# A change to a kernel

A Trainium2 kernel in raw Bass for eight cores. Each change is traced through the code before it is run; then its result is given, and at the end why.

## The inputs

From the reference program:

~~~python
kernel_name = 'mk_decoder_preln_d1_seqx_r8_0b6122'
~~~

The reference program's inputs, by name, type and shape, before any split over the cores:

~~~text
x: float32 [4, 256, 128]
ctx_1024: float32 [4, 1601, 128]
L0_attn_P_q: float32 [16, 128, 64]
L0_attn_P_k: float32 [16, 128, 64]
L0_attn_P_v: float32 [16, 128, 64]
L0_attn_P_o: float32 [16, 128, 64]
L0_xattn_Wq: float32 [128, 1024]
L0_xattn_bq: float32 [1024]
L0_xattn_Wk: float32 [128, 1024]
L0_xattn_bk: float32 [1024]
L0_xattn_Wv: float32 [128, 1024]
L0_xattn_bv: float32 [1024]
L0_xattn_Wo: float32 [1024, 128]
L0_xattn_bo: float32 [128]
L0_xattn_ln_gamma: float32 [128]
L0_xattn_ln_beta: float32 [128]
L0_ffn_w_gate: int32 [384, 128]
L0_ffn_w_up: int32 [384, 128]
L0_ffn_w_down: int32 [128, 384]
~~~

## The kernel

This version passes the check below. Parts that the changes do not touch are left out, as marked.

~~~python
from contextlib import ExitStack
import concourse.bass as bass
from concourse import mybir
ALU = mybir.AluOpType
ACT = mybir.ActivationFunctionType
AX = mybir.AxisListType
F32 = mybir.dt.float32
F32R = mybir.dt.float32r
BF16 = mybir.dt.bfloat16
I32 = mybir.dt.int32
EPS = 1e-5
MASKED = -1e30
CORES = 8
P = 128
def decoder_layer(nc, x, mask, ctx_t, ctx_k, pq, pk, pv, po, wq, bq_t, wk_t, bk_t, wv_t, bv_t, wo, bo, gamma, beta,
                  w_gate_t, w_up_t, w_down_t, out):
    SQ, D = x.shape
    SK = ctx_t.shape[1]
    HV = pv.shape[1]
    DK = 64
    H = HV // DK
    NP = H // 2
    KT = -(-SK // P)
    KL = SK - (KT - 1) * P
    FT = KT - 1
    SKP = SK + SK % 2
    BANK = 512
    CUTS = (0, BANK, 2 * BANK, 2 * BANK + (SK - 2 * BANK) // 4 * 2, SK)
    CH = len(CUTS) - 1
    HID = w_gate_t.shape[1]
    HT = HID // P
    TEMP = 1.0 / float(DK) ** 0.5
    SHARP = float(DK) ** 0.5
    GROUPS = H // 4
    with ExitStack() as ctx:
        def sb(name, shape, dt=F32):
            return ctx.enter_context(nc.sbuf_tensor(name, shape, dt))
        def pb(name, shape):
            return ctx.enter_context(nc.psum_tensor(name, shape, F32))
        def sem(name):
            return ctx.enter_context(nc.semaphore(name))
        w_pq, w_pk, w_pv = sb("w_pq", [P, HV]), sb("w_pk", [P, HV]), sb("w_pv", [P, HV])
        w_po = sb("w_po", [P, NP, D])
        w_wq = sb("w_wq", [P, HV])
        w_wk = sb("w_wk", [P, NP, D])
        w_wv = sb("w_wv", [P, NP, D])
        w_wo = sb("w_wo", [P, NP, D])
        bq_c, bk_c, bv_c = sb("bq_c", [P, NP]), sb("bk_c", [P, NP]), sb("bv_c", [P, NP])
# ... lines 49 to 52 left out
        ctx_raw = sb("ctx_raw", [P, SKP])
        keys_raw = sb("keys_raw", [P, KT, D])
        ident = sb("ident", [P, P])
# ... lines 56 to 59 left out
        bk_heads, bq_heads = sb("bk_heads", [P, NP, 2]), sb("bq_heads", [P, 2])
# ... lines 61 to 63 left out
        w_vo = sb("w_vo", [P, H, D])
        gate_w, up_w = sb("gate_w", [P, HID]), sb("up_w", [P, HID])
        down_w = sb("down_w", [P, HT, D])
        ctx_hi, ctx_lo = sb("ctx_hi", [P, SKP], F32R), sb("ctx_lo", [P, SKP], F32R)
        keys_hi, keys_lo = sb("keys_hi", [P, KT, D], F32R), sb("keys_lo", [P, KT, D], F32R)
        x_in = sb("x_in", [P, 2, D])
# ... lines 70 to 80 left out
        head_ones = sb("head_ones", [P, 2])
        qs = sb("qs", [P, NP, P])
        q_c = sb("q_c", [P, NP, P])
        qf_hi, qf_lo = sb("qf_hi", [P, H, P], F32R), sb("qf_lo", [P, H, P], F32R)
        t_bk, t_bk8 = sb("t_bk", [P, H]), sb("t_bk8", [P, H])
        mx, mx3, nb, ebias = sb("mx", [P, H, CH]), sb("mx3", [P, H]), sb("nb", [P, H]), sb("ebias", [P, H])
        spare = sb("spare", [P, 1])
        sums, sum1, rsum = sb("sums", [P, H, CH]), sb("sum1", [P, H]), sb("rsum", [P, H])
# ... lines 89 to 95 stand in the diff
        o_self_t = probs[:, 1, 0:HV].rearrange("p (c n) -> p c n", c=NP)
        ps_s = pb("ps_s", [P, 4, 512])
        ps_t = [pb("ps_t0", [P, 512]), pb("ps_t1", [P, 512])]
        ps_zy = pb("ps_zy", [P, 2, 512])
        ps_z, ps_y = ps_zy[:, 0, :], ps_zy[:, 1, :]
        x_got, mask_got = sem("x_got"), sem("mask_got")
        pq_got, pk_got, pv_got, po_got = sem("pq_got"), sem("pk_got"), sem("pv_got"), sem("po_got")
        wq_got, wk_got, wv_got, wo_got = sem("wq_got"), sem("wk_got"), sem("wv_got"), sem("wo_got")
        ctx_got, keys_got = sem("ctx_got"), sem("keys_got")
        bias_got, rows_got, ffn_got = sem("bias_got"), sem("rows_got"), sem("ffn_got")
# ... lines 106 to 112 stand in the diff
        var_done, rstd_done = sem("var_done"), sem("rstd_done")
        xn0_done, xt0_mm, warm_done, xt0_dve = sem("xn0_done"), sem("xt0_mm"), sem("warm_done"), sem("xt0_dve")
        xn_done, xt_mm, xt_cp = sem("xn_done"), sem("xt_mm"), sem("xt_cp")
        qs_mm, ks_mm, qs_done, ks_done = sem("qs_mm"), sem("ks_mm"), sem("qs_done"), sem("ks_done")
# ... lines 117 to 124 stand in the diff
        g1_done = sem("g1_done")
        t_mm, t_done = sem("t_mm"), sem("t_done")
        qf_mm, qfhi_done, qflo_done = sem("qf_mm"), sem("qfhi_done"), sem("qflo_done")
        s_mm, ebias_done, exp_done = sem("s_mm"), sem("ebias_done"), sem("exp_done")
        pt_mm, pthi_done, ptlo_done = sem("pt_mm"), sem("pthi_done"), sem("ptlo_done")
        av_mm, z_cp, zlast_cp, y_mm, y_added = (sem(n) for n in ("av_mm", "z_cp", "zlast_cp", "y_mm", "y_added"))
# ... lines 131 to 136 stand in the diff
        QF_PARTS = [(0, 0, 1), (1, 0, 1), (0, 1, 3), (1, 1, 3), (0, 4, 4), (1, 4, 4)]
        def qf_bank(part):
            return ps_t[part][:, :] if part < 2 else ps_zy[:, part % 2, :]
        def qf_part(part):
            a, p0, n = QF_PARTS[part]
            src = qf_bank(part)[:, 0:n * P].rearrange("p (c n) -> p c n", n=P)
            heads = slice(2 * p0 + a, 2 * (p0 + n - 1) + a + 1, 2)
            return src, qf_hi[:, heads, :], qf_lo[:, heads, :]
        def qf_parts_for(h):
            return max(i + 1 for i, (a, p0, n) in enumerate(QF_PARTS) if a == h % 2 and p0 <= h // 2 < p0 + n)
        def logit_bank(g):
# ... lines 148 to 155 stand in the diff
        def vo_bank(n, a):
            return (ps_s[:, a, :], ps_zy[:, a, :])[n]
        def y_last(a):
# ... lines 159 to 168 stand in the diff
        def group_tiles(g):
            return range(4 * g, min(4 * g + 4, KT))
        def tile_keys(i):
            return P if i < FT else KL
        def turned_group(u, g):
            j, a, n = u // 2, u % 2, tile_keys(4 * g)
            tiles = slice(group_tiles(g).start, group_tiles(g).stop)
# ... lines 176 to 180 left out
        def _(sp):
            def load(s, dst, src):
                sp.dma_start(dst, src).then_inc(s, 16)
            load(x_got, x_in[:, :, :], x.rearrange("(t p) d -> p t d", p=P))
# ... lines 185 to 195 stand in the diff
            load(wo_got, w_wo[:, :, :], wo.rearrange("(c p) d -> p c d", p=P))
            load(wk_got, w_wk[:, :, :], wk_t)
            load(keys_got, keys_raw[:, 0:FT, :], ctx_k[0:FT * P].rearrange("(i p) d -> p i d", p=P))
            load(keys_got, keys_raw[0:KL, FT, :], ctx_k[FT * P:SK])
            load(rows_got, bo_row[:, :], bo.partition_broadcast(P))
# ... lines 201 to 209 left out
        def _(pool):
            steps = [0]
            def then(ins):
                steps[0] += 1
                ins.then_inc(pool_step, 1)
                pool.wait_ge(pool_step, steps[0])
# ... lines 216 to 224 left out
            pool.tensor_copy(ident_b[:, :], ident[:, :]).then_inc(identb_done, 1)
# ... lines 226 to 228 left out
            pool.memset(head_ones[DK:P, 1:2], 1.0).then_inc(ones_done, 1)
            pool.wait_ge(ones_done, 1)
            then(pool.memset(bk_heads[:, :, :], 0.0))
            then(pool.memset(bq_heads[:, :], 0.0))
            pool.memset(ctx_raw[:, SK:SKP], 0.0).then_inc(pad_done, 1)
            pool.wait_ge(pad_done, 1)
            inverse_root(0, 2)
# ... lines 236 to 252 stand in the diff
                cols = slice(CUTS[k], CUTS[k + 1] if k < CH - 1 else SKP)
                pool.tensor_tensor(ctx_lo[:, cols], ctx_raw[:, cols], ctx_hi[:, cols].bitcast(F32),
                                   ALU.subtract).then_inc(ctx_split, 1)
                pool.wait_ge(ctx_split, k + 1)
            own_products(0)
            pool.wait_ge(ctxhi_done, 1)
            context_rest(0)
            context_rest(1)
# ... lines 261 to 266 stand in the diff
                pool.wait_ge(keyshi_done, k + 1)
                pool.tensor_tensor(keys_lo[0:rows, tiles, :], keys_raw[0:rows, tiles, :],
                                   keys_hi[0:rows, tiles, :].bitcast(F32), ALU.subtract).then_inc(keys_split, 1)
                pool.wait_ge(keys_split, k + 1)
            then(pool.memset(ones[:, :], 1.0))
            pool.wait_ge(wo_got, 16)
# ... lines 273 to 275 left out
            while half:
                ins = pool.tensor_tensor(bv_wo[:, 0:half, :], bv_wo[:, 0:half, :], bv_wo[:, half:2 * half, :], ALU.add)
# ... lines 278 to 281 left out
            pool.wait_ge(bv_done, 1)
            pool.wait_ge(ffn_got, 48)
            for k, (scaled, whole) in enumerate(((gate_w[:, :], gate_int[:, :]), (up_w[:, :], up_int[:, :]),
# ... lines 285 to 290 stand in the diff
        @block.tensor
        def _(pe):
            def fold_values(first, last):
                for p in range(first, last):
                    for a in range(2):
                        rows = slice(a * DK, (a + 1) * DK)
                        mm = pe.matmul(vo_bank(p // 4, a)[:, p % 4 * P:(p % 4 + 1) * P], w_wv[rows, p, :],
                                       w_wo[rows, p, :], start=True, stop=True)
                    mm.then_inc(fold_mm, 1)
# ... lines 300 to 306 left out
            def stay_warm(n, bank):
                for _k in range(n):
                    pe.matmul(bank[:, 0:P], warm[:, :], warm[:, :], start=True, stop=True)
# ... lines 310 to 319 left out
            def self_q(n):
                for p in range(4 * n, 4 * n + 4):
                    mm = pe.matmul(ps_t[n][:, (p % 4) * P:(p % 4 + 1) * P], w_pq[:, p * P:(p + 1) * P], xt0[:, 0:P],
                                   start=True, stop=True)
                mm.then_inc(qs_mm, 1)
            def self_k(n):
                for p in range(2 * n, 2 * n + 2):
                    dst, cols = ps_s[:, n, (p % 2) * SQ:(p % 2 + 1) * SQ], slice(p * P, (p + 1) * P)
                    mm = pe.matmul(dst, w_pk[:, cols], xt0[:, :], start=True, stop=True)
                mm.then_inc(ks_mm, 1)
            def logits(g):
                banks = logit_bank(g)
                for j in range(2):
                    p = 2 * g + j
                    for a in range(2):
                        rows = slice(a * DK, (a + 1) * DK)
                        mm = pe.matmul(banks[:, a, j, :], qs[rows, p, :], ks[rows, p, :], start=False, stop=(j == 1))
                        if j == 1:
                            mm.then_inc(logit_mm, 1)
            def masks(g):
                for a in range(2):
                    mask_logits(logit_bank(g)[:, a])
            def diagonal(k):
# ... lines 343 to 349 stand in the diff
                pe.wait_ge(qs_done, n + 1)
                pe.matmul(ps_t[n][:, :], xt0[:, 0:P], w_pv[:, n * BANK:(n + 1) * BANK], start=True,
                          stop=True).then_inc(vs_mm, 1)
# ... lines 353 to 413 stand in the diff
            pe.wait_ge(bk_done, 1)
            for a in range(2):
# ... lines 416 to 443 stand in the diff
                                   start=True, stop=True)
                mm.then_inc(t_mm, 1)
            def scores(u, c):
# ... lines 447 to 459 stand in the diff
                pe.wait_ge(exp_done, CH * u + chunks_for(g))
                if TG * u + g >= 2:
                    pe.wait_ge(ptlo_done, TG * u + g - 1)
                for i in group_tiles(g):
                    n = tile_keys(i)
                    mm = pe.transpose(ps_t[g % 2][0:n, (i % 4) * P:(i % 4 + 1) * P], probs[:, u % 2, i * P:i * P + n],
                                      ident[:, :])
                mm.then_inc(pt_mm, 1)
            def context_sum(j, s, z, first, last):
# ... lines 469 to 472 left out
                return pe.matmul(z, c[0:n, i, :], pt[0:n, j % 2, i, :, :].rearrange("p a n -> p (a n)"),
                                 start=first, stop=last)
            def weigh(j, first, last):
# ... lines 476 to 483 stand in the diff
                if first < last == AV_STEPS:
                    pe.wait_ge(ptlo_done, TG * (2 * j + 2))
                for s in range(first, last):
                    mm = context_sum(j, s, ps_z[:, 0:2 * P], s == 0, s == AV_STEPS - 1)
                    if s == AV_STEPS - 1:
                        mm.then_inc(av_mm, 1)
            def project(j):
                pe.wait_ge(z_cp, j + 1)
                pe.wait_ge(vo_cp, 4)
                pe.wait_ge(y_added, j + 1)
                for a in range(2):
                    mm = pe.matmul(ps_y[:, a * P:(a + 1) * P], z_sb[:, j % 2, a, :], w_vo[:, 2 * j + a, :],
                                   start=True, stop=True)
                mm.then_inc(y_mm, 1)
            AV_STEPS = 3 * KT
# ... lines 499 to 520 stand in the diff
                    if j >= 0:
                        weigh(j, AV_CUTS[4 * (u % 2) + k], AV_CUTS[4 * (u % 2) + k + 1])
# ... lines 523 to 550 stand in the diff
                    some(2)
                    turn(u, 3)
                    some(3)
                else:
                    some(0)
                    turn(u, 0)
                    some(1)
# ... lines 558 to 560 left out
                    last = NP - 1
# ... lines 562 to 571 left out
                    for s in range(3 * FT, AV_STEPS):
                        mm = context_sum(last, s, z_last, False, s == AV_STEPS - 1)
# ... lines 574 to 599 left out
        def _(act):
            def copy_vo(first, last, a):
                bank = vo_bank(first // 4, a)
# ... lines 603 to 611 left out
            def exp_self(g, i):
                act.wait_ge(nmax_done, 2 * g + i // 2 + 1)
                logit = logit_bank(g)[:, i // 2, i % 2, :]
                act.activation(logit, logit, ACT.Exp, bias=nmx[:, 4 * g + i:4 * g + i + 1],
                               accum_out=sums_s[:, 4 * g + i:4 * g + i + 1]).then_inc(es_done, 1)
            def exp_diagonal(k):
                heads = slice(k * H // 2, (k + 1) * H // 2)
                act.wait_ge(gap_done, k + 1)
                act.activation(e_diag[:, heads], gap[:, heads], ACT.Exp).then_inc(ediag_done, 1)
            act.wait_ge(xt0_mm, 2)
# ... lines 622 to 642 stand in the diff
            def cross_bias(p, src):
                act.activation(q_c[:, p, :], src, ACT.Identity, bias=bq_c[:, p:p + 1]).then_inc(qc_act, 1)
            def round_queries(part):
                act.wait_ge(qf_mm, part + 1)
                src, hi, _lo = qf_part(part)
                if part < 2:
                    act.activation(hi, src, ACT.Identity, bias=kq_bias[:, part:part + 1]).then_inc(qfhi_done, 1)
                else:
                    act.activation(hi, src, ACT.Copy).then_inc(qfhi_done, 1)
            act.wait_ge(wqk_cp, 1)
            round_queries(0)
# ... lines 654 to 665 stand in the diff
                    if u >= 2:
                        act.wait_ge(pt_mm, TG * (u - 1))
                w = chunk_width(c)
                act.activation(probs[:, u % 2, CUTS[c]:CUTS[c + 1]], ps_s[:, c, 0:w], ACT.Exp,
                               bias=ebias[:, u:u + 1], scale=TEMP,
                               accum_out=sums[:, u, c:c + 1]).then_inc(exp_done, 1)
            def round_turned(u, g):
# ... lines 673 to 676 left out
                src, hi, _lo = turned_group(u, g)
                act.activation(hi, src, ACT.Copy).then_inc(pthi_done, 1)
            def copy_z(j):
                act.wait_ge(av_mm, j + 1)
                if j >= 2:
                    act.wait_ge(y_mm, j - 1)
# ... lines 683 to 689 stand in the diff
                    round_turned(u - 1, 3)
                if u % 2 == 0 and u >= 4:
                    copy_z(u // 2 - 2)
                exps(u, 2)
                round_turned(u, 0)
# ... lines 695 to 706 stand in the diff
            act.activation(spare[:, :], spare[:, :], ACT.Silu).then_inc(spare_done, 1)
            act.wait_ge(xt2_mm, 1)
            act.activation(xt2[:, :], ps_t[0][:, 0:P], ACT.Copy).then_inc(xt2_cp, 1)
            act.wait_ge(rstd3_done, 1)
            for c in range(HT):
                act.wait_ge(gate_mm, c + 1)
                act.activation(h_gate[:, c, :], ps_s[:, c, 0:P], ACT.Silu, scale=rstd3[:, 0:1]).then_inc(gate_done, 1)
            for c in range(HT - 1):
                act.wait_ge(ht_mm, c + 1)
                act.activation(h_t[:, c, :], ps_s[:, c, 0:P], ACT.Copy).then_inc(ht_cp, 1)
        @block.vector
        def _(dve):
# ... lines 719 to 723 left out
            def then(ins):
                dve.wait_ge(dve_step, mark(ins))
# ... lines 726 to 745 left out
            def keep_k(n):
                dve.wait_ge(ks_mm, n + 1)
                dve.tensor_copy(ks[:, 2 * n:2 * n + 2, :],
                                ps_s[:, n, :].rearrange("p (c n) -> p c n", n=SQ)).then_inc(ks_done, 1)
            def maxima_self(g, a):
                dve.wait_ge(logit_mm, 2 * g + a + 1)
                cols = slice(4 * g + 2 * a, 4 * g + 2 * a + 2)
                dve.tensor_reduce(nmx[:, cols], logit_bank(g)[:, a], AX.X, ALU.max, negate=True).then_inc(nmax_done, 1)
            def diagonal_gap(k):
                heads = slice(k * H // 2, (k + 1) * H // 2)
# ... lines 756 to 762 stand in the diff
                dve.wait_ge(es_done, heads.stop)
                inverted = mark(dve.reciprocal(rsum_s[:, heads], sums_s[:, heads]))
                dve.wait_ge(ediag_done, heads.start // 8 + 1)
                dve.wait_ge(dve_step, inverted)
                then(dve.tensor_tensor(w_diag[:, heads], e_diag[:, heads], rsum_s[:, heads], ALU.mult))
            def weigh_values(heads):
                n, first = heads.stop - heads.start, heads.start % 8 * DK
                dve.wait_ge(vs_mm, heads.start // 8 + 1)
                dve.tensor_tensor(o_self[:, heads.start * DK:heads.stop * DK].rearrange("p (h k) -> p h k", k=DK),
                                  ps_t[heads.start // 8][:, first:first + n * DK].rearrange("p (h k) -> p h k", k=DK),
                                  w_diag[:, heads].unsqueeze(2).broadcast_to([P, n, DK]), ALU.mult).then_inc(os_done, 1)
            def copy_turned(n, first, last):
                dve.wait_ge(ot_mm, n)
                dve.tensor_copy(o_self_t[:, first:last, :],
# ... lines 777 to 813 stand in the diff
            rest_summed = []
            def centre_rest():
                dve.wait_ge(dve_step, rest_summed[0])
                then(dve.bn_stats(xb_stats[:, :], xb[:, :]))
# ... lines 818 to 831 left out
            def query_rest(part):
                src, hi, lo = qf_part(part)
                dve.wait_ge(qfhi_done, part + 1)
                if part < 2:
                    dve.scalar_tensor_tensor(out=lo, in0=src, scalar=kq_bias[:, part:part + 1], in1=hi.bitcast(F32),
                                             op0=ALU.add, op1=ALU.subtract).then_inc(qflo_done, 1)
                else:
                    dve.tensor_tensor(lo, src, hi.bitcast(F32), ALU.subtract).then_inc(qflo_done, 1)
            def copy_share(k, first, last, bank):
                dve.wait_ge(t_mm, k + 1)
                heads = slice(2 * first, 2 * last)
                share = bank[:, 0:2 * (last - first)]
                dve.tensor_copy(t_bk[:, heads], share)
                dve.tensor_scalar(t_bk8[:, heads], share, TEMP, None, ALU.mult).then_inc(t_done, 1)
            def maximum(u, c):
                dve.wait_ge(s_mm, CH * u + (FIRST_ORDER.index(c) if u == 0 else c) + 1)
                return dve.tensor_reduce(mx[:, u, c:c + 1], ps_s[:, c, 0:chunk_width(c)], AX.X, ALU.max)
            def first_maxima(u):
                return dve.tensor_reduce(mx3[:, u:u + 1], mx[:, u, 0:CH - 1], AX.X, ALU.max)
            def exp_bias(u):
# ... lines 852 to 862 stand in the diff
                                       ALU.add))
                dve.tensor_scalar(ebias[:, u:u + 1], nb[:, u:u + 1], -TEMP, t_bk8[:, u:u + 1], ALU.mult,
                                  ALU.add).then_inc(ebias_done, 1)
            def rest_turned(u, g):
# ... lines 867 to 870 left out
                src, hi, lo = turned_group(u, g)
                dve.tensor_tensor(lo, src, hi.bitcast(F32), ALU.subtract).then_inc(ptlo_done, 1)
            def sum_weights(j):
                dve.wait_ge(exp_done, CH * (2 * j + 2))
                heads = slice(2 * j, 2 * j + 2)
                return dve.tensor_reduce(sum1[:, heads], sums[:, heads, :], AX.X, ALU.add)
            def inverse_weights(j):
                heads = slice(2 * j, 2 * j + 2)
                return dve.reciprocal(rsum[:, heads], sum1[:, heads])
            def add_head(j, a):
                dve.wait_ge(y_mm, j + 1 if j < NP - 1 else j + 1 + a)
                return dve.scalar_tensor_tensor(out=y[:, :],
                                                in0=ps_y[:, a * P:(a + 1) * P] if j < NP - 1 else y_last(a),
                                                scalar=rsum[:, 2 * j + a:2 * j + a + 1], in1=y[:, :],
                                                op0=ALU.mult, op1=ALU.add)
            query_rest(0)
# ... lines 887 to 899 stand in the diff
                if more:
                    maximum(u + 1, 0)
                if u > 0:
                    rest_turned(u - 1, 3)
                if j >= 0 and u % 2 == 0:
                    inverted = mark(inverse_weights(j))
                if more:
                    maximum(u + 1, 1)
                rest_turned(u, 0)
                if more:
                    exp_bias(u + 1)
# ... lines 911 to 921 stand in the diff
                    centre_rest()
                if j >= 0 and u % 2 == 0:
# ... lines 924 to 978 left out
    rows = x.shape[1] // 2
# ... lines 980 to 983 left out
    heads = a["L0_attn_P_q"].shape[0]
# ... lines 985 to 1006 left out
    for core in range(CORES):
# ... lines 1008 to 1028 left out
~~~

## The check

Each version is built for the chip and then run in the instruction-level simulator with its race detector on. The run must end, and the outputs must be finite and agree with the reference within bounds. A version can fail by a data race, a semaphore race, a deadlock, NaN or inf, wrong values, a read of memory that it has not written, or a refusal by the build. The simulator fills memory that was never written with NaN and refuses most reads of bytes that still belong to an earlier tile. The race detector takes semaphore waits and drains, with what follows from them, as order. Queue order serves between TensorE's matmuls and transposes, except in the row-tile case below; on another engine it does not order a compute instruction's write after an earlier compute instruction's read, whatever the distance. It also counts as data races, when nothing orders them, two engines on one PSUM bank and 32-partition quadrant, reads included; two matmuls from different row tiles of one tiling mode into one bank and quadrant; and two Pool instructions in which different Q7 cores both read or both write the same 16 partitions, the cores being counted from each operand's start partition. A wait on an engine's compute instruction covers its earlier compute instructions. Most reads of SBUF or PSUM bytes last written under another tensor's name are refused, padding included.

## Change 1, to the kernel above

~~~diff
--- before.py
+++ after.py
@@ -89,7 +89,9 @@
         probs = sb("probs", [P, 2, SK])
         pt_hi, pt_lo = sb("pt_hi", [P, 2, KT, 2, P], F32R), sb("pt_lo", [P, 2, KT, 2, P], F32R)
         z_sb = sb("z_sb", [P, 2, 2, P])
-        h_gate, h_act, h_t = sb("h_gate", [P, HT, P]), sb("h_act", [P, HT, P]), sb("h_t", [P, HT, P])
+        h_all = sb("h_all", [P, 3, HT, P])
+        h_gate, h_act, h_t = h_all[:, 0], h_all[:, 1], h_all[:, 2]
+        qf_raw = h_all[:, :, :, :].rearrange("p k c n -> p (k c) n")
         ks = w_vo[:, :, :].rearrange("p h d -> p (h d)").rearrange("p (c n) -> p c n", n=SQ)
         qk_prod = probs[:, 1, 0:HV].rearrange("p (c n) -> p c n", c=NP)
         o_self = probs[:, 0, 0:HV]
@@ -106,7 +108,7 @@
         ident_done, identb_done = sem("ident_done"), sem("identb_done")
         mask_done = sem("mask_done")
         ones_done, pad_done, bk_done, bv_done = sem("ones_done"), sem("pad_done"), sem("bk_done"), sem("bv_done")
-        ctxhi_done, ctx_split, keyshi_done, keys_split = (sem(n) for n in ("ctxhi_done", "ctx_split", "keyshi_done",
+        ks1_done, ctxhi_done, ctx_split, keyshi_done, keys_split = (sem(n) for n in ("ks1_done", "ctxhi_done", "ctx_split", "keyshi_done",
                                                                             "keys_split"))
         ffn_scaled, spare_done = sem("ffn_scaled"), sem("spare_done")
         dve_step, pool_step = sem("dve_step"), sem("pool_step")
@@ -117,8 +119,8 @@
         xt0_act, prod_done, diag_mm = sem("xt0_act"), sem("prod_done"), sem("diag_mm")
         gap_done, ediag_done = sem("gap_done"), sem("ediag_done")
         logit_mm, nmax_done, es_done = sem("logit_mm"), sem("nmax_done"), sem("es_done")
-        vs_mm, os_done, ot_mm, ot_cp, ys_mm, x1_done = (sem(n) for n in ("vs_mm", "os_done", "ot_mm", "ot_cp", "ys_mm",
-                                                                         "x1_done"))
+        vs_mm, os_done, ot_mm, ot_cp, ys_mm, x1_done = (sem(n) for n in ("vs_mm", "os_done", "ot_mm",
+                                                                                  "ot_cp", "ys_mm", "x1_done"))
         wqt_mm, wqt_cp, wqk_mm, wqk_cp = sem("wqt_mm"), sem("wqt_cp"), sem("wqk_mm"), sem("wqk_cp")
         fold_mm, vo_cp, bo_mm, bo_done = sem("fold_mm"), sem("vo_cp"), sem("bo_mm"), sem("bo_done")
         qc_mm, qc_act, qc_dve = sem("qc_mm"), sem("qc_act"), sem("qc_dve")
@@ -131,6 +133,7 @@
         gate_mm, up_mm, gate_done, hact_done, down_mm = (sem(n) for n in ("gate_mm", "up_mm", "gate_done", "hact_done",
                                                                            "down_mm"))
         fin_done, out_put = sem("fin_done"), sem("out_put")
+        qraw_done, qpool_done, qpool_hi = sem("qraw_done"), sem("qpool_done"), sem("qpool_hi")
         x2c_done, xt2_mm, xt2_cp, ht_mm, ht_cp = (sem(n) for n in ("x2c_done", "xt2_mm", "xt2_cp", "ht_mm", "ht_cp"))
         htlast_cp, var3_done, rstd3_done = sem("htlast_cp"), sem("var3_done"), sem("rstd3_done")
         block = ctx.enter_context(nc.Block())
@@ -148,8 +151,8 @@
             banks = (ps_zy[:, :, :], ps_s[:, 0:2, :], ps_s[:, 2:4, :], ps_zy[:, :, :])[g]
             return banks.rearrange("p a (j n) -> p a j n", j=2)
         def turned(first, n=1):
-            bank = (ps_s[:, 0, :], ps_s[:, 1, :], ps_s[:, 3, :], ps_t[first % 2][:, :])[first // 2]
-            col = first % 2 * P
+            bank, col = ((ps_s[:, 0, :], first * P) if first < 4 else (ps_s[:, 1, :], (first - 4) * P) if first < 6
+                         else (ps_s[:, 3, :], (first - 6) * P))
             return bank[:, col:col + n * P]
         def up_bank(c):
             return (ps_s[:, 3, :], ps_z, ps_y)[c]
@@ -159,10 +162,10 @@
             return (ps_z, ps_s[:, 2, :])[a][:, 0:P]
         def chunk_width(c):
             return CUTS[c + 1] - CUTS[c]
-        WARM, LEAD_WARM, VALUE_WARM, TURN_WARM = 32, 6, 10, 12
-        DIAG = ps_s[:, 0, 0:H], ps_s[:, 2, 2 * P:2 * P + H]
+        WARM, LEAD_WARM = 42, 4
+        DIAG = ps_t[1][:, 0:H]
         Y_SELF = ps_s[:, 2, 0:P]
-        WQ_TURN = ps_t[1][:, 0:P]
+        WQ_TURN = ps_s[:, 3, 3 * P:4 * P]
         FIRST_ORDER = (2, 0, 1, 3)
         TAIL_WARM = 13
         TG = -(-KT // 4)
@@ -185,11 +188,11 @@
             load(pq_got, w_pq[:, :], pq)
             load(pk_got, w_pk[:, :], pk)
             load(mask_got, mask_in[:, :], mask)
+            load(ctx_got, ctx_raw[:, 0:SK], ctx_t)
             load(pv_got, w_pv[:, :], pv)
             load(bias_got, bq_c[:, :], bq_t)
             load(bias_got, bk_c[:, :], bk_t)
             load(bias_got, bv_c[:, :], bv_t)
-            load(ctx_got, ctx_raw[:, 0:SK], ctx_t)
             load(wq_got, w_wq[:, :], wq)
             load(po_got, w_po[:, :, :], po.rearrange("(c p) d -> p c d", p=P))
             load(wv_got, w_wv[:, :, :], wv_t)
@@ -236,17 +239,11 @@
             pool.wait_ge(mask_got, 16)
             pool.tensor_copy(mask_b[:, :, :], mask_in[:, :].unsqueeze(1).broadcast_to([P, 2, SQ])).then_inc(mask_done, 1)
             pool.wait_ge(mask_done, 1)
-            pool.wait_ge(bias_got, 48)
-            for a in range(2):
-                rows = slice(a * DK, (a + 1) * DK)
-                then(pool.tensor_copy(bq_heads[rows, a:a + 1], bq_c[rows, 0:1]))
-            then(pool.tensor_copy(bk_heads[0:DK, :, 0], bk_c[0:DK, :]))
-            pool.tensor_copy(bk_heads[DK:P, :, 1], bk_c[DK:P, :]).then_inc(bk_done, 1)
-            pool.wait_ge(bk_done, 1)
             def own_products(k):
                 half = slice(k * NP // 2, (k + 1) * NP // 2)
                 pool.wait_ge(qs_done, k + 1)
-                pool.wait_ge(ks_done, 2 * k + 2)
+                pool.wait_ge(ks_done, 2 * k + 1)
+                pool.wait_ge(ks1_done, 1)
                 pool.tensor_tensor(qk_prod[:, half, :], qs[:, half, :], ks[:, half, 0:P], ALU.mult).then_inc(prod_done, 1)
                 pool.wait_ge(prod_done, k + 1)
             def context_rest(k):
@@ -261,6 +258,13 @@
             own_products(1)
             context_rest(2)
             context_rest(3)
+            pool.wait_ge(bias_got, 48)
+            for a in range(2):
+                rows = slice(a * DK, (a + 1) * DK)
+                then(pool.tensor_copy(bq_heads[rows, a:a + 1], bq_c[rows, 0:1]))
+            then(pool.tensor_copy(bk_heads[0:DK, :, 0], bk_c[0:DK, :]))
+            pool.tensor_copy(bk_heads[DK:P, :, 1], bk_c[DK:P, :]).then_inc(bk_done, 1)
+            pool.wait_ge(bk_done, 1)
             inverse_root(1)
             pool.wait_ge(xn_done, 1)
             for k, (rows, tiles) in enumerate(((P, slice(0, FT)), (KL, slice(FT, KT)))):
@@ -285,6 +289,13 @@
                                                  (down_w[:, :, :], down_int[:, :, :]))):
                 pool.tensor_scalar(scaled, whole, 1.0 / 127.0, None, ALU.mult).then_inc(ffn_scaled, 1)
                 pool.wait_ge(ffn_scaled, k + 1)
+            for part in range(4, len(QF_PARTS)):
+                _src, hi, lo = qf_part(part)
+                raw = qf_raw[:, 4 * (part - 4):4 * (part - 3), :]
+                pool.wait_ge(qraw_done, part - 3)
+                pool.tensor_copy(hi, raw).then_inc(qpool_hi, 1)
+                pool.wait_ge(qpool_hi, part - 3)
+                pool.tensor_tensor(lo, raw, hi.bitcast(F32), ALU.subtract).then_inc(qpool_done, 1)
             inverse_root(2)
             pool.wait_ge(var3_done, 1)
             pool.tensor_tensor(rstd3[:, :], var3[:, :], nhalf[:, 0:1], ALU.pow).then_inc(rstd3_done, 1)
@@ -343,7 +354,7 @@
                 pe.wait_ge(ones_done, 1)
                 pe.wait_ge(prod_done, k + 1)
                 for p in range(k * NP // 2, (k + 1) * NP // 2):
-                    mm = pe.matmul(DIAG[k][:, 2 * p:2 * p + 2], qk_prod[:, p, :], head_ones[:, :], start=True, stop=True)
+                    mm = pe.matmul(DIAG[:, 2 * p:2 * p + 2], qk_prod[:, p, :], head_ones[:, :], start=True, stop=True)
                 mm.then_inc(diag_mm, 1)
             def values(n):
                 pe.wait_ge(pv_got, 16)
@@ -353,61 +364,65 @@
             pe.wait_ge(pq_got, 16)
             pe.wait_ge(xt0_dve, 1)
             self_q(0)
+            self_q(1)
             pe.wait_ge(pk_got, 16)
             pe.wait_ge(xt0_act, 1)
             self_k(0)
-            self_q(1)
+            self_k(1)
             pe.wait_ge(mask_done, 1)
             masks(0)
             pe.wait_ge(qs_done, 1)
             pe.wait_ge(ks_done, 1)
             logits(0)
-            self_k(1)
             self_k(2)
-            pe.wait_ge(ks_done, 2)
+            pe.wait_ge(ks1_done, 1)
             masks(1)
             logits(1)
             self_k(3)
+            diagonal(0)
             pe.wait_ge(qs_done, 2)
-            pe.wait_ge(ks_done, 4)
+            pe.wait_ge(ks_done, 3)
             masks(2)
             logits(2)
-            values(0)
             pe.wait_ge(es_done, 4)
             masks(3)
             logits(3)
-            pe.wait_ge(wq_got, 16)
-            pe.transpose(WQ_TURN, w_wq[:, 0:P], ident[:, :]).then_inc(wqt_mm, 1)
-            pe.wait_ge(es_done, 8)
-            diagonal(0)
-            pe.wait_ge(wqt_cp, 1)
-            values(1)
-            stay_warm(VALUE_WARM, ps_s[:, 1, :])
+            values(0)
+            pe.wait_ge(gap_done, 1)
+            diagonal(1)
             def turn_self(c):
                 return pe.transpose(turned(c), o_self[:, c * P:(c + 1) * P], ident[:, :])
             def project_self(c):
                 return pe.matmul(Y_SELF, o_self_t[:, c, :], w_po[:, c, :], start=False, stop=(c == NP - 1))
-            for g in range(2):
-                pe.wait_ge(os_done, g + 1)
-                turn_self(2 * g)
-                turn_self(2 * g + 1).then_inc(ot_mm, 1)
             pe.wait_ge(es_done, 12)
-            diagonal(1)
-            pe.wait_ge(wv_got, 16)
-            pe.wait_ge(wo_got, 16)
-            pe.wait_ge(ot_cp, 2)
-            fold_values(0, 4)
+            pe.wait_ge(wq_got, 16)
+            pe.transpose(WQ_TURN, w_wq[:, 0:P], ident[:, :]).then_inc(wqt_mm, 1)
+            pe.wait_ge(os_done, 1)
+            for c in range(4):
+                mm = turn_self(c)
+            mm.then_inc(ot_mm, 1)
+            pe.wait_ge(gap_done, 2)
+            values(1)
+            pe.matmul(Y_SELF, ident[:, :], x_in[:, 0, :], start=True, stop=False)
             pe.wait_ge(po_got, 16)
-            pe.wait_ge(gap_done, 2)
-            pe.matmul(Y_SELF, ident[:, :], x_in[:, 0, :], start=True, stop=False)
-            for c in range(4):
-                project_self(c)
-            pe.wait_ge(os_done, 3)
+            pe.wait_ge(ot_cp, 1)
+            project_self(0)
+            project_self(1)
+            pe.wait_ge(os_done, 2)
             turn_self(4)
             turn_self(5).then_inc(ot_mm, 1)
-            pe.wait_ge(ot_cp, 3)
+            project_self(2)
+            pe.wait_ge(wqt_cp, 1)
+            pe.wait_ge(os_done, 3)
+            turn_self(6)
+            turn_self(7).then_inc(ot_mm, 1)
+            project_self(3)
+            pe.wait_ge(ot_cp, 2)
             project_self(4)
             project_self(5)
+            pe.wait_ge(ot_cp, 3)
+            project_self(6)
+            project_self(7).then_inc(ys_mm, 1)
             pe.wait_ge(es_done, H)
             pe.wait_ge(wqt_cp, 1)
             pe.wait_ge(wk_got, 16)
@@ -416,28 +431,25 @@
                 rows = slice(a * DK, (a + 1) * DK)
                 pe.matmul(ps_zy[:, a, 0:P], wq_turned[rows, :], w_wk[rows, 0, :], start=True, stop=True)
             pe.matmul(ps_y[:, P:P + 2], w_wk[:, 0, :], bq_heads[:, :], start=True, stop=True).then_inc(wqk_mm, 1)
-            for c in range(NP - 2, NP):
-                pe.wait_ge(os_done, c - 2)
-                turn_self(c).then_inc(ot_mm, 1)
-            for c in range(NP - 2, NP):
-                pe.wait_ge(ot_cp, c - 2)
-                mm = project_self(c)
-            mm.then_inc(ys_mm, 1)
+            pe.wait_ge(wv_got, 16)
+            pe.wait_ge(wo_got, 16)
+            fold_values(0, 4)
             pe.wait_ge(wqk_cp, 1)
-            fold_values(4, NP)
-            stay_warm(TURN_WARM, ps_t[1])
+            fold_values(4, 6)
             def cross_q(first, last, bank):
                 for p in range(first, last):
                     mm = pe.matmul(bank[:, (p - first) * P:(p - first + 1) * P], w_wq[:, p * P:(p + 1) * P], xt1[:, :],
                                    start=True, stop=True)
                 mm.then_inc(qc_mm, 1)
             def fold_queries(part):
-                a, p0, n = QF_PARTS[part]
-                rows = slice(a * DK, (a + 1) * DK)
+                _a, p0, n = QF_PARTS[part]
                 for j in range(n):
-                    mm = pe.matmul(qf_bank(part)[:, j * P:(j + 1) * P], w_wk[rows, p0 + j, :], q_c[rows, p0 + j, :],
-                                   start=True, stop=True)
-                mm.then_inc(qf_mm, 1)
+                    for a in range(2):
+                        rows = slice(a * DK, (a + 1) * DK)
+                        mm = pe.matmul(qf_bank(part + a)[:, j * P:(j + 1) * P], w_wk[rows, p0 + j, :],
+                                       q_c[rows, p0 + j, :], start=True, stop=True)
+                        if j == n - 1:
+                            mm.then_inc(qf_mm, 1)
             def bk_share(first, last, bank):
                 for p in range(first, last):
                     mm = pe.matmul(bank[:, 2 * (p - first):2 * (p - first) + 2], q_c[:, p, :], bk_heads[:, p, :],
@@ -447,13 +459,15 @@
                 last = CUTS[c + 1] if c < CH - 1 else SKP
                 keys, dst = slice(CUTS[c], last), ps_s[:, c, 0:last - CUTS[c]]
                 first = c == (FIRST_ORDER[0] if u == 0 else 0)
-                if first:
+                if first and u < 8:
                     pe.wait_ge(qfhi_done, qf_parts_for(u))
+                elif first:
+                    pe.wait_ge(qpool_done, qf_parts_for(u) - 4)
                 if u > 0:
                     pe.wait_ge(exp_done, CH * (u - 1) + c + 1)
                 pe.matmul(dst, qf_hi[:, u, :], ctx_hi[:, keys], start=True, stop=False)
                 pe.matmul(dst, qf_hi[:, u, :], ctx_lo[:, keys], start=False, stop=False)
-                if first:
+                if first and u < 8:
                     pe.wait_ge(qflo_done, qf_parts_for(u))
                 pe.matmul(dst, qf_lo[:, u, :], ctx_hi[:, keys], start=False, stop=True).then_inc(s_mm, 1)
             def turn(u, g):
@@ -476,8 +490,7 @@
                 if first == 0 < last:
                     pe.wait_ge(ptlo_done, TG * (2 * j + 2) - 1)
                     if j == 0:
-                        pe.wait_ge(qflo_done, 5)
-                        pe.wait_ge(t_done, 2)
+                        pe.wait_ge(qraw_done, 2)
                         pe.wait_ge(keys_split, 2)
                     else:
                         pe.wait_ge(z_cp, j)
@@ -499,22 +512,22 @@
             AV_CUTS = (0, 3, 6, 18, 18, 21, 25, AV_STEPS, AV_STEPS)
             pe.wait_ge(xn_done, 1)
             pe.transpose(ps_t[0][:, 0:P], xn1[:, :], ident[:, :]).then_inc(xt_mm, 1)
+            fold_values(6, NP)
             pe.wait_ge(xt_cp, 1)
             for a in range(2):
                 pe.matmul(qf_bank(a)[:, 0:P], w_qk[:, a, :], xt1[:, :], start=True, stop=True).then_inc(qf_mm, 1)
-            cross_q(0, 4, ps_s[:, CH - 1, :])
-            pe.wait_ge(ctx_split, 2)
-            for c in FIRST_ORDER:
-                if c == CH - 1:
-                    pe.wait_ge(qc_act, 4)
-                scores(0, c)
-            pe.wait_ge(qflo_done, 1)
-            bk_share(0, 4, ps_t[0][:, :])
-            pe.wait_ge(vo_cp, 4)
-            fold_queries(2)
-            fold_queries(3)
+            cross_q(0, 1, ps_s[:, CH - 1, :])
+            pe.wait_ge(ctx_split, 4)
+            scores(0, FIRST_ORDER[0])
+            scores(0, FIRST_ORDER[1])
+            pe.wait_ge(qc_act, 1)
+            bk_share(0, 1, ps_t[0][:, :])
+            scores(0, FIRST_ORDER[2])
+            scores(0, FIRST_ORDER[3])
             pe.wait_ge(qflo_done, 2)
-            cross_q(4, NP, ps_t[1][:, :])
+            cross_q(1, 4, ps_t[1][:, :])
+            pe.wait_ge(t_done, 1)
+            cross_q(4, NP, ps_t[0][:, :])
             for u in range(H):
                 j = u // 2 - 1
                 def some(k):
@@ -523,28 +536,24 @@
                 if u + 1 < H:
                     scores(u + 1, 0)
                     if u == 0:
-                        pe.wait_ge(t_done, 1)
+                        pe.wait_ge(qc_dve, 2)
                     turn(u, 0)
                     scores(u + 1, 1)
-                    if u == 0:
-                        pe.wait_ge(qc_dve, 1)
                     some(0)
                     turn(u, 1)
                     scores(u + 1, 2)
                     scores(u + 1, 3)
                     some(1)
                     if u == 0:
+                        pe.wait_ge(vo_cp, 4)
+                        fold_queries(2)
+                        bk_share(1, NP, ps_z[:, 3 * P:])
+                    if u == 1:
+                        pe.wait_ge(t_done, 2)
                         pe.wait_ge(qflo_done, 4)
                         fold_queries(4)
-                    if u == 1:
-                        pe.wait_ge(qflo_done, 5)
-                        bk_share(4, NP, ps_z)
                     turn(u, 2)
-                    if u == 1:
-                        pe.wait_ge(vo_cp, 4)
-                        fold_queries(5)
                     if u == 3:
-                        pe.wait_ge(qflo_done, len(QF_PARTS))
                         value_bias(ps_y[:, 0:P])
                     if u % 2 == 0 and u >= 4:
                         project(u // 2 - 2)
@@ -622,21 +631,23 @@
             act.activation(xt0[:, P:SQ], ps_s[:, 2, 0:P], ACT.Copy).then_inc(xt0_act, 1)
             keep_q(0)
             keep_q(1)
-            for g in range(GROUPS - 1):
+            act.wait_ge(ks_mm, 2)
+            act.activation(ks[:, 2:4, :], ps_s[:, 1, :].rearrange("p (c n) -> p c n", n=SQ), ACT.Copy).then_inc(ks1_done, 1)
+            act.wait_ge(ctx_got, 16)
+            act.wait_ge(pad_done, 1)
+            act.activation(ctx_hi[:, :], ctx_raw[:, :], ACT.Copy).then_inc(ctxhi_done, 1)
+            for g in range(GROUPS):
                 for i in range(4):
                     exp_self(g, i)
-            exp_diagonal(0)
-            for i in range(2):
-                exp_self(GROUPS - 1, i)
+                if g == 1:
+                    exp_diagonal(0)
             exp_diagonal(1)
-            for i in range(2, 4):
-                exp_self(GROUPS - 1, i)
+            act.wait_ge(keys_got, 32)
+            for rows, tiles in ((P, slice(0, FT)), (KL, slice(FT, KT))):
+                act.activation(keys_hi[0:rows, tiles, :], keys_raw[0:rows, tiles, :], ACT.Copy).then_inc(keyshi_done, 1)
             act.wait_ge(wqk_mm, 1)
             act.activation(w_qk[:, :, :], ps_zy[:, :, 0:P], ACT.Copy)
             act.activation(kq_bias[:, :], ps_y[:, P:P + 2], ACT.Copy).then_inc(wqk_cp, 1)
-            act.wait_ge(keys_got, 32)
-            for rows, tiles in ((P, slice(0, FT)), (KL, slice(FT, KT))):
-                act.activation(keys_hi[0:rows, tiles, :], keys_raw[0:rows, tiles, :], ACT.Copy).then_inc(keyshi_done, 1)
             act.wait_ge(fold_mm, 4)
             copy_vo(0, 4, 0)
             copy_vo(0, 4, 1)
@@ -654,12 +665,13 @@
             round_queries(1)
             act.wait_ge(qc_mm, 1)
             act.wait_ge(bias_got, 48)
-            for p in range(4):
-                cross_bias(p, ps_s[:, CH - 1, p * P:(p + 1) * P])
+            cross_bias(0, ps_s[:, CH - 1, 0:P])
             act.wait_ge(fold_mm, NP)
             copy_vo(4, NP, 0)
             copy_vo(4, NP, 1)
-            round_queries(2)
+            def keep_raw(part):
+                act.wait_ge(qf_mm, part + 1)
+                act.activation(qf_raw[:, 4 * (part - 4):4 * (part - 3), :], qf_part(part)[0], ACT.Copy).then_inc(qraw_done, 1)
             def exps(u, c):
                 if c == 0:
                     act.wait_ge(ebias_done, u + 1)
@@ -683,7 +695,6 @@
                 act.activation(z_sb[:, j % 2, :, :], ps_z[:, 0:2 * P].rearrange("p (a n) -> p a n", a=2),
                                ACT.Copy).then_inc(z_cp, 1)
             exps(0, 0)
-            round_queries(3)
             for u in range(H):
                 exps(u, 1)
                 if u > 0:
@@ -695,12 +706,16 @@
                 exps(u, 3)
                 round_turned(u, 1)
                 if u == 0:
-                    round_queries(4)
+                    act.wait_ge(t_mm, 2)
+                    round_queries(2)
                 round_turned(u, 2)
                 if u + 1 < H:
                     exps(u + 1, 0)
+                if u == 0:
+                    round_queries(3)
                 if u == 1:
-                    round_queries(5)
+                    keep_raw(4)
+                    keep_raw(5)
             round_turned(H - 1, 3)
             copy_z(NP - 2)
             act.wait_ge(spare_done, 2)
@@ -756,7 +771,7 @@
                 dve.wait_ge(diag_mm, k + 1)
                 dve.wait_ge(nmax_done, GROUPS * (k + 1))
                 dve.tensor_tensor(gap[:, heads].rearrange("p (g a j) -> p g a j", a=2, j=2),
-                                  DIAG[k][:, heads].rearrange("p (g j a) -> p g a j", a=2, j=2),
+                                  DIAG[:, heads].rearrange("p (g j a) -> p g a j", a=2, j=2),
                                   nmx[:, heads].rearrange("p (g a j) -> p g a j", a=2, j=2),
                                   ALU.add).then_inc(gap_done, 1)
             def weights(heads):
@@ -777,37 +792,27 @@
                                 turned(first, last - first).rearrange("p (c n) -> p c n", n=P)).then_inc(ot_cp, 1)
             keep_k(0)
             maxima_self(0, 0)
-            keep_k(1)
             maxima_self(0, 1)
             keep_k(2)
             maxima_self(1, 0)
             maxima_self(1, 1)
             keep_k(3)
+            diagonal_gap(0)
             maxima_self(2, 0)
             maxima_self(2, 1)
-            dve.wait_ge(ctx_got, 16)
-            dve.wait_ge(pad_done, 1)
-            dve.tensor_copy(ctx_hi[:, :], ctx_raw[:, :]).then_inc(ctxhi_done, 1)
-            maxima_self(GROUPS - 1, 0)
-            maxima_self(GROUPS - 1, 1)
+            weights(slice(0, 8))
+            maxima_self(3, 0)
+            maxima_self(3, 1)
+            weigh_values(slice(0, 8))
+            diagonal_gap(1)
             dve.wait_ge(wqt_mm, 1)
             dve.tensor_copy(wq_turned[:, :], WQ_TURN).then_inc(wqt_cp, 1)
-            diagonal_gap(0)
-            weights(slice(0, 8))
-            weigh_values(slice(0, 4))
-            weigh_values(slice(4, 8))
-            copy_turned(1, 0, 2)
-            copy_turned(2, 2, 4)
-            diagonal_gap(1)
-            weights(slice(8, 12))
+            copy_turned(1, 0, 4)
+            weights(slice(8, H))
             weigh_values(slice(8, 12))
-            copy_turned(3, 4, 6)
-            weights(slice(12, 14))
-            weigh_values(slice(12, 14))
-            weights(slice(14, H))
-            weigh_values(slice(14, H))
-            copy_turned(4, NP - 2, NP - 1)
-            copy_turned(5, NP - 1, NP)
+            weigh_values(slice(12, H))
+            copy_turned(2, 4, 6)
+            copy_turned(3, 6, NP)
             dve.wait_ge(ys_mm, 1)
             normalise(1, [Y_SELF], [xn1[:, :]], xn_done)
             dve.tensor_copy(x1[:, :], Y_SELF).then_inc(x1_done, 1)
@@ -852,11 +857,10 @@
                 third = mark(maximum(u, CH - 2 if u > 0 else FIRST_ORDER[CH - 2]))
                 maximum(u, CH - 1)
                 dve.wait_ge(dve_step, third)
-                if u == 8:
+                if u == 2:
                     dve.wait_ge(t_done, 2)
                 three = mark(first_maxima(u))
                 if u == 0:
-                    copy_share(0, 0, 4, ps_t[0][:, :])
                     dve.wait_ge(t_done, 1)
                 dve.wait_ge(dve_step, three)
                 then(dve.tensor_scalar(nb[:, u:u + 1], mx[:, u, CH - 1:CH], mx3[:, u:u + 1], t_bk[:, u:u + 1], ALU.max,
@@ -887,13 +891,17 @@
             query_rest(1)
             for c in FIRST_ORDER[:CH - 2]:
                 maximum(0, c)
+            copy_share(0, 0, 1, ps_t[0][:, :])
             exp_bias(0)
-            query_rest(2)
-            dve.wait_ge(qc_mm, 2)
-            dve.wait_ge(bias_got, 48)
-            dve.tensor_tensor(q_c[:, 4:NP, :], ps_t[1][:, 0:(NP - 4) * P].rearrange("p (c n) -> p c n", n=P),
-                              bq_c[:, 4:NP].unsqueeze(2).broadcast_to([P, NP - 4, P]), ALU.add).then_inc(qc_dve, 1)
-            query_rest(3)
+            def keep_queries(k, first, last, bank):
+                dve.wait_ge(qc_mm, k)
+                dve.wait_ge(bias_got, 48)
+                dve.tensor_tensor(q_c[:, first:last, :],
+                                  bank[:, 0:(last - first) * P].rearrange("p (c n) -> p c n", n=P),
+                                  bq_c[:, first:last].unsqueeze(2).broadcast_to([P, last - first, P]),
+                                  ALU.add).then_inc(qc_dve, 1)
+            keep_queries(2, 1, 4, ps_t[1])
+            keep_queries(3, 4, NP, ps_t[0])
             for u in range(H):
                 more = u + 1 < H
                 j = u // 2 - 2
@@ -911,11 +919,9 @@
                 rest_turned(u, 1)
                 rest_turned(u, 2)
                 if u == 0:
-                    query_rest(4)
-                if u == 1:
-                    copy_share(1, 4, NP, ps_z)
-                if u == 2:
-                    query_rest(5)
+                    query_rest(2)
+                    copy_share(1, 1, NP, ps_z[:, 3 * P:])
+                    query_rest(3)
                 if u == 3:
                     start_sums()
                 if u == 5:
~~~

### Trace

1. Hunks in order.
- h_gate, h_act and h_t become slices of one `h_all`; `qf_raw` is a view of it.
- New semaphores `ks1_done`, `qraw_done`, `qpool_done`, `qpool_hi`.
- `turned` now uses ps_s bank 0 (c 0-3), bank 1 (4, 5) and bank 3 (6, 7); DIAG moves to ps_t[1] cols 0:H; WQ_TURN to ps_s bank 3 cols 384:512.
- ctx is loaded earlier.
- Pool: bias work moves after `context_rest(3)`; `own_products` waits on `2 * k + 1` and `ks1_done`; Pool splits query parts 4 and 5.
- PE: the self-attention order, the fold schedule, `fold_queries` over both halves, cross_q as 1+3+4 pairs, bk_share as 1+7.
- ACT: takes ks 2:4, ctx_hi and `keep_raw`, and rounds keys earlier.
- DVE: new order, `keep_queries`, `copy_share(1, ...)` at u == 0.

2. Sizes. The row-tiled code fits H=16, NP=8, GROUPS=4 (`weights(slice(8, H))`, parts up to pair 7). SQ=256, since `self_k` places two of them in a bank. `up_bank` has three entries, so HT=3 fits, and qf_raw has 9 blocks; parts 4 and 5 use 0:4 and 4:8. h_all takes the bytes of the three old tensors.

3. Keys. `self_k(0)` and `self_k(1)` write ps_s banks 0 and 1. DVE takes bank 0 (ks_done 1), ACT takes bank 1 (ks1_done 1), then DVE takes `keep_k(2)` and `keep_k(3)` (ks_done 2, 3). `masks(1)` overwrites banks 0 and 1 after ks_done 1 and ks1_done 1. `masks(2)` overwrites banks 2 and 3 after `pe.wait_ge(ks_done, 3)`. Pool k=0 reads pairs 0-3 after ks_done 1 and ks1_done; k=1 reads pairs 4-7 after ks_done 3. All counts fit.

4. Does `diagonal(0)` write ps_t[1] while ACT's `keep_q(1)` still reads it? It stands before `pe.wait_ge(qs_done, 2)`. But PE has passed `pe.wait_ge(ks1_done, 1)`, and that ACT instruction follows `keep_q(1)`; a wait on a compute instruction covers the engine's earlier compute instructions. Closed.

5. DIAG afterwards. DVE reads cols 0:8 after diag_mm 1. `diagonal(1)` follows `pe.wait_ge(gap_done, 1)`, so no PE write meets the DVE read. `values(1)` overwrites the bank after gap_done 2. Each `start=True` clears bits and not data by the Trainium skill's PSUM page, and nothing accumulates there.

6. A cycle in self-attention? DVE `weights(0:8)` needs es_done 8 and ediag_done 1; ACT's `exp_diagonal(0)` follows group 1 and needs gap_done 1, already issued by DVE. `maxima_self(3, ...)` needs logits(3), for which PE needs only es_done 4. PE waits for os_done 1 before values(1); `weigh_values(slice(0, 8))` needs vs_mm 1 from values(0), earlier on PE. gap_done 2 needs prod_done 2; Pool first passes ctx_hi, which ACT makes after ctx_got and pad_done. wqt_mm comes after es_done 12, which needs groups 0-2 and, through `exp_diagonal(0)` before group 2 on ACT, gap_done 1, but not group 3. No cycle.

7. Turned outputs. os_done 1 covers heads 0-7, cols 0:512, four transposes into bank 0, free since es_done 12. os_done 2 covers heads 8-11 (c 4, 5) and os_done 3 heads 12-15 (c 6, 7). Bank 3 still holds WQ_TURN for DVE: `pe.wait_ge(wqt_cp, 1)` stands before `turn_self(6)`. Copies (1,0,4), (2,4,6), (3,6,8) match ot_mm 1, 2, 3. Projections 0-3 follow ot_cp 1, 4-5 ot_cp 2, 6-7 ot_cp 3. Y_SELF alone uses bank 2, so no start clears its bits.

8. o_self_t shares bytes with qk_prod. `copy_turned(1, 0, 4)` writes after ot_mm 1, later on PE than both `diagonal` calls. ks shares w_vo; copy_vo follows fold_mm 4, after every PE read and, through prod_done 2, Pool's reads.

9. Value folds. `fold_values(0, 4)` writes banks 0 and 1 after ot_cp 3. `fold_values(4, 6)` writes ps_zy after wqk_cp 1, and pairs 6 and 7 follow; ACT reads that region only at fold_mm 8. Halves a=0 and a=1 go to different banks, so row tiles do not share one. scores(0,2) waits for qfhi_done 1, which stands behind `copy_vo(0, 4, 1)` on ACT, so banks 0 and 1 are free for scores(0,0) and scores(0,1).

10. bk_share(0,1) writes ps_t[0], where query part 0 was read. scores(0,2) is `first` with u < 8, so it waited for qflo_done 1. scores(0,3) overwrites bank 3 after qc_act 1. cross_q(1,4) into ps_t[1] follows qflo_done 2; cross_q(4,NP) into ps_t[0] follows t_done 1. qc_mm reaches 2 and 3, as `keep_queries` asks. turn(0,0) and turn(0,1) reuse both banks after `pe.wait_ge(qc_dve, 2)`.

11. u = 0, bank ps_z. fold_queries(2) raises qf_mm to 3 and 4, then bk_share writes ps_z cols 384:398. Can ACT read ps_z meanwhile on qf_mm 3? `act.wait_ge(t_mm, 2)` precedes `round_queries(2)`. DVE reads part 2 after qfhi_done 3, then copies the share; ACT then reads ps_y, a different bank. The earlier PSUM reader, copy_vo, is covered by vo_cp 4. ACT's wait for t_mm 2 follows exps(0,3), which is all that scores(1,3) needs, so no cycle.

12. t_bk use. Share 0 gives heads 0 and 1, share 1 heads 2-15. exp_bias(2) runs in DVE trip u=1 and waits for t_done 2; that copy was issued in trip u=0. exp_bias(1) uses share 0, already waited for.

13. u = 1. fold_queries(4) waits for t_done 2 and qflo_done 4, so nobody reads ps_zy. qf_mm becomes 5 and 6; ACT's keep_raw(4) reads ps_z after its last write and keep_raw(5) reads ps_y. At u=2, `pe.wait_ge(qraw_done, 2)` guards ps_z before context sums and, in queue order, `value_bias(ps_y[:, 0:P])` at u=3. Dropping the t_done 2 wait there is covered by the u=1 wait.

14. Pool split. qraw_done 1 and 2 precede its reads; `hi` is reread after qpool_hi. Part 4 gives heads 8,10,12,14 and part 5 heads 9,11,13,15. scores(8) waits for 5-4=1 and scores(9) for 2; for u≥8 both hi and lo are complete at that value, so the skipped qflo wait is not needed. Operands are SBUF and start at partition 0, legal for Pool with the same cores throughout. Rounding to F32R by a Pool copy: the Trainium skill does not say how it rounds; lo is taken from hi as stored, so a rounding difference goes into lo. What remains is a small doubt about values.

15. Does Pool arrive in time? Before this loop it waits for loads, xn_done and keyshi_done; ACT now rounds keys before wqk. bv_done precedes it, so value_bias at u=3 is not held. No cycle.

16. Reuse of h_all. ACT writes h_gate in the feed-forward part, after all scores, hence after qpool_done 2. Same tensor name, so no refused read. `inverse_root(2)` after the last subtraction is partly left out.

17. Moved bias copies: each uses `then` or waits for bk_done, and PE waits for bk_done before bq_heads and bk_heads. ctx_hi reaches PE through ctx_split 4.

18. No fault was found. The riskiest new access is bk_share into ps_z beside ACT's query rounding, closed by `act.wait_ge(t_mm, 2)`. Remaining doubt is in left-out lines and the Pool rounding. The forecast is a pass.

Verdict before the run: it passes the check (chance of passing: 84 in 100).

### Result

The version passed the check.

## Why change 1 passed

A near version failed with a data race:

~~~text
RaceCondition: Single-core race (core 0)
READ(w_vo) without proper synchronization with prior op WRITE(w_vo) which is DVE instruction #17, but this READ is only synchronized with DVE instructions through #14.
Prior Instruction I-1790 : DVE TensorCopy out=[dt.float32@w_vo_set+1536:[[2048, 128], [1, 512]]] in=[dt.float32@ps_s_set+1536:[[2048, 128], [1, 512]]]  update:S[ks_done]++1
Current Instruction I-114 :  PL TensorTensor out=[dt.float32@probs_set+2113:[[3202, 128], [1, 512]]] in=[dt.float32@qs_set+512:[[1024, 128], [1, 512]], dt.float32@w_vo_set+1024:[[2048, 128], [256, 4], [1, 128]]] op=AluOpType.mult  update:S[prod_done]++1
~~~

From that version to this one:

~~~diff
--- before.py
+++ after.py
@@ -243,5 +243,5 @@
                 half = slice(k * NP // 2, (k + 1) * NP // 2)
                 pool.wait_ge(qs_done, k + 1)
-                pool.wait_ge(ks_done, 2 * k + 1 - k)
+                pool.wait_ge(ks_done, 2 * k + 1)
                 pool.wait_ge(ks1_done, 1)
                 pool.tensor_tensor(qk_prod[:, half, :], qs[:, half, :], ks[:, half, 0:P], ALU.mult).then_inc(prod_done, 1)
@@ -540,6 +540,4 @@
                     turn(u, 0)
                     scores(u + 1, 1)
-                    if u == 2:
-                        pe.wait_ge(t_done, 3)
                     some(0)
                     turn(u, 1)
@@ -550,5 +548,5 @@
                         pe.wait_ge(vo_cp, 4)
                         fold_queries(2)
-                        bk_share(1, 2, ps_z[:, 3 * P:])
+                        bk_share(1, NP, ps_z[:, 3 * P:])
                     if u == 1:
                         pe.wait_ge(t_done, 2)
@@ -562,6 +560,4 @@
                     some(2)
                     turn(u, 3)
-                    if u == 1:
-                        bk_share(2, NP, ps_t[1][:, 3 * P:])
                     some(3)
                 else:
@@ -864,6 +860,4 @@
                 if u == 2:
                     dve.wait_ge(t_done, 2)
-                if u == 4:
-                    dve.wait_ge(t_done, 3)
                 three = mark(first_maxima(u))
                 if u == 0:
@@ -916,6 +910,4 @@
                 if u > 0:
                     rest_turned(u - 1, 3)
-                if u == 2:
-                    copy_share(2, 2, NP, ps_t[1][:, 3 * P:])
                 if j >= 0 and u % 2 == 0:
                     inverted = mark(inverse_weights(j))
@@ -929,5 +921,5 @@
                 if u == 0:
                     query_rest(2)
-                    copy_share(1, 1, 2, ps_z[:, 3 * P:])
+                    copy_share(1, 1, NP, ps_z[:, 3 * P:])
                     query_rest(3)
                 if u == 3:
~~~

The message points at Pool's second product. ACT now drains ks pairs 2-3 under `ks1_done`, so DVE's `ks_done` counts only three copies: `keep_k(0)`, `keep_k(2)`, `keep_k(3)`. `own_products(1)` reads pairs 4-7, so it needs the third, and `pool.wait_ge(ks_done, 2 * k + 1)` gives 3 at k=1; `ks1_done` covers pairs 2-3 for k=0.

The near version waited on `2 * k + 1 - k`: the same 1 at k=0, but 2 at k=1. Of the two copies into pairs 4-7, that covers only `keep_k(2)`. The message names the pair: DVE instruction #17, the TensorCopy I-1790, writes `w_vo_set+1536`, which is ks pairs 6-7 at 256 columns each. Pool's I-114 reads the first 128 columns of each of four 256-column blocks from +1024, pairs 4-7, ordered only through #14. Counting the two `maxima_self(1, ...)` between, #14 is `keep_k(2)` and #17 is `keep_k(3)`. The code's semaphore count decides the case, under the checker's stated rule that semaphore waits and drains, with what follows from them, count as order. The near version's split `bk_share` is not in the message; its effect alone is not run.

The trace in hindsight. The forecast was right. Step 3 decided it: "k=1 reads pairs 4-7 after ks_done 3", the exact count that the near version lowered to 2. Recounted: `bk_share(1, NP, ...)` writes 14 columns, 384:398, and parts 4 and 5 release at `qpool_done` 1 and 2. Step 4 leans on the left-out body of `keep_q`, and step 16 on the partly left-out `inverse_root(2)`. The pass settles step 14's doubt about the Pool copy into F32R for the simulator only; rounding on a chip is not run.

To carry over. When one copy in a series moves to another engine and its own semaphore, recount the old semaphore's increments and check, for every later reader, that the value it waits for includes the last copy it reads.
